# A change to a kernel

A Trainium2 kernel in raw Bass. Each change is traced through the code before it is run; then its result is given, and at the end why.

## The inputs

From the reference program:

~~~python
kernel_name = 'mk_pixart_resid_d2_seqx_r4_68aa6a'
~~~

The reference program's inputs, by name, type and shape:

~~~text
x: float32 [16, 256, 256]
cond_1024: float32 [16, 256]
ctx_1024: float32 [16, 256, 256]
L0_xcond_W: float32 [256, 256]
L0_xcond_U: float32 [256, 256]
L0_ffn_Win: float32 [256, 64]
L0_ffn_bin_: float32 [64]
L0_ffn_W1: float32 [64, 16]
L0_ffn_b1: float32 [64, 16]
L0_ffn_W2: float32 [64, 16]
L0_ffn_b2: float32 [64]
L0_ffn_Wout: float32 [64, 256]
L0_ffn_bout: float32 [256]
L1_xcond_attn1_wq: float32 [256, 1024]
L1_xcond_attn1_wk: float32 [256, 1024]
L1_xcond_attn1_wv: float32 [256, 1024]
L1_xcond_attn1_wo: float32 [1024, 256]
L1_xcond_attn1_bo: float32 [256]
L1_xcond_attn2_wq: float32 [256, 1024]
L1_xcond_attn2_wk: float32 [256, 1024]
L1_xcond_attn2_wv: float32 [256, 1024]
L1_xcond_attn2_wo: float32 [1024, 256]
L1_xcond_attn2_bo: float32 [256]
L1_xcond_ff_w1: float32 [256, 2048]
L1_xcond_ff_b1: float32 [2048]
L1_xcond_ff_w2: float32 [1024, 256]
L1_xcond_ff_b2: float32 [256]
L1_xcond_norm1_w: float32 [256, 512]
L1_xcond_norm1_b: float32 [512]
L1_xcond_norm2_w: float32 [256, 512]
L1_xcond_norm2_b: float32 [512]
L1_xcond_norm3_w: float32 [256, 512]
L1_xcond_norm3_b: float32 [512]
L1_ffn_router_w: float32 [8, 256]
L1_ffn_wg: float32 [8, 256, 1024]
L1_ffn_wu: float32 [8, 256, 1024]
L1_ffn_wd: float32 [8, 1024, 256]
~~~

## The kernel

This version passes the check below. Parts that the changes do not touch are left out, as marked.

~~~python
from contextlib import ExitStack, contextmanager
import concourse.bass as bass
from concourse import mybir
ALU = mybir.AluOpType
ACT = mybir.ActivationFunctionType
AX = mybir.AxisListType
# ... lines 7 to 12 stand in the diff
        self.base, self.n = start, 0
        engine_tallies.append(self)
    def next(self, more=1):
        self.n += more
        return self.base + self.n
    def now(self):
        return self.base + self.n
@contextmanager
def repeat(eng, times, tallies, per):
    before = [(t, t.base, t.n) for t in tallies]
    with eng.Fori(0, times) as i:
        for t, base, n in before:
# ... lines 25 to 27 left out
        for t, base, n in before:
            assert t.n == per.get(t, 0), (t.n, per.get(t, 0), tallies.index(t))
    for t, base, n in before:
        t.base, t.n = base, n + times * per.get(t, 0)
def build(nc, x_in, cond_in, ctx_in, L0W, L0U, Win, bin_, W1, b1, W2, b2, Wout, bout,
          wq1, wk1, wv1, wo1, bo1, wq2, wk2, wv2, wo2, bo2, ffw1, ffb1, ffw2, ffb2,
          n1w, n1b, n2w, n2b, n3w, n3b, router_w, wg, wu, wd, out):
    B, S, D = x_in.shape
    DK = D // P
    BT = S // P
    GB = 2
    G = B // GB
    GT = GB * BT
    GS = GB * S
    NT = B * BT
    M = Win.shape[1]
    INNER = W1.shape[1]
    DI = wq1.shape[1]
    DH = 64
# ... lines 47 to 49 left out
    E = router_w.shape[0]
    NFE = wg.shape[2] // P
    CAP = int(1.25 * B * S / E)
    ET = CAP // P
    EH = CAP // 2
    SLOTS = E * CAP
    BLOCKS = SLOTS // P
    EPS = 1e-5
    assert GS == 512 and 2 * M == P and CAP % P == 0 and EH <= 512 and E % 2 == 0
    fac2_dram = nc.dram_tensor("cond_rows", [B, D], F32).ap()
    x3n_dram = nc.dram_tensor("x3_normed_rows", [B * S, D], F32).ap()
    CUTS = 2 * HP + NF
    NR = 3
    two = range(2)
    cut_tiles = nc.dram_tensor("cut_tiles", [CUTS, P, 4 * DK * P], F32).ap()
    with ExitStack() as ctx:
        def sb(name, shape, dt=F32):
            return ctx.enter_context(nc.sbuf_tensor(name, shape, dt))
        def sem(name):
            return ctx.enter_context(nc.semaphore(name))
        bank = [ctx.enter_context(nc.psum_tensor(f"bank{i}", [P, 512], F32)) for i in range(8)]
        attn = sb("attn", [P, NT * D])
        parts = sb("parts", [P, 30208], F32R)
        F_SIZE = 6144
        arena = sb("arena", [P, F_SIZE])
        xgs = [sb("xg", [P, GT, D]), sb("xg2", [P, GT, D])]
# ... lines 76 to 81 left out
        ident = sb("ident", [P, P])
        ones = sb("ones", [P, P])
        upper = sb("upper", [P, P])
# ... lines 85 to 101 left out
        warm = sb("warm", [P, 2 * G])
# ... lines 103 to 109 left out
        slot_token = sb("slot_token", [P, BLOCKS], U32)
        slot_weight = sb("slot_weight", [P, BLOCKS])
        def carve(tensor, sizes):
            at, views = 0, []
            for n in sizes:
                views.append(tensor[:, at:at + n])
                at += n
            assert at <= tensor.shape[1], at
            return views
# ... lines 119 to 131 left out
        def as_f32(ap):
            return ap.bitcast(F32)
# ... lines 134 to 276 left out
            def _(act):
                mine = []
                tr, fac, sd = Tally(mine), Tally(mine), Tally(mine)
                def turned():
                    act.wait_ge(tr_done, tr.next(2))
                    act.activation(nT[:, 1, :], bank[1][:, :], ACT.Copy).then_inc(hT_act, 1)
                def scores(g, more):
                    for j in range(2):
                        act.wait_ge(fac_done, fac.next())
                        act.activation(th[:, 2 * j:2 * j + 2, :], bank[2 + j][:, :], ACT.Tanh).then_inc(tanh_ready, 1)
                    if more:
                        turned()
                    for b in range(GB):
                        act.wait_ge(s_done, sd.next())
                        act.activation(attn[:, bass.ds((GT * g + b * DK) * D, DK * D)], bank[4 + b][:, :], ACT.Copy)
                turned()
                with repeat(act, G - 1, mine, {tr: 2, fac: 2, sd: 2}) as g:
                    scores(g, True)
                scores(G - 1, False)
# ... lines 296 to 347 left out
            def _(dve):
                mine = []
                own, rs, tr, x0, x1 = (Tally(mine) for _ in range(5))
                xl = (x0, x1)
                def group(p):
                    dve.wait_ge(x_loaded[p], xl[p].next(16))
                    layer_norm_stats(dve, ALL, lambda t: xbuf[p][:, t, :], own, dve_own, var_ready)
                    layer_norm_apply(dve, ALL, lambda t: xbuf[p][:, t, :], lambda t: hat[:, t, :], rs, rstd_ready, hat_ready)
                def turned():
                    dve.wait_ge(tr_done, tr.next(2))
                    dve.tensor_copy(nT[:, 0, :], bank[0][:, :]).then_inc(hT_dve, 1)
                def pair():
                    group(0)
                    turned()
                    group(1)
                    turned()
                group(0)
                dve.wait_ge(tc_done, 1)
                dve.tensor_copy(condT[:, :, :], bank[0][:, 0:DK * B].rearrange("p (k b) -> p k b", k=DK)).then_inc(tc_copied, 1)
                dve.tensor_copy(routerT[:, :, :], bank[0][:, 64:64 + DK * E].rearrange("p (k e) -> p k e", k=DK)).then_inc(tc_copied, 1)
                dve.wait_ge(f2_done, 1)
                dve.tensor_copy(fac2_nat, bank[7][0:B, 0:D]).then_inc(f2_copied, 1)
                turned()
                group(1)
                turned()
                with repeat(dve, G // 2 - 1, mine, {own: 2 * (GT + 2), rs: 2, tr: 4, x0: 16, x1: 16}) as i:
                    pair()
# ... lines 375 to 378 left out
        raw_in = [sem(f"raw_in{i}") for i in range(4)]
        raw_hi = sem("raw_hi")
        raw_lo = sem("raw_lo")
# ... lines 382 to 386 left out
        raw = [t[:, :, :].rearrange("p t d -> p (t d)") for t in (xg, z, hat, ctx_nat)]
        pieces = []
# ... lines 389 to 397 left out
            def _(sp):
                for n, w in enumerate((n1w, n2w, n3w)):
                    sp.dma_start(normw[n], kd(w)).then_inc(normw_loaded, 16)
                for j, (src, _, _) in enumerate(pieces):
                    if j >= 4:
                        sp.wait_ge(raw_lo, j - 3)
                    dst = raw[j % 4] if len(src.shape) == 2 else raw[j % 4].rearrange("p (h n) -> p h n", h=4)
                    sp.dma_start(dst, src).then_inc(raw_in[j % 4], 16)
            @block.gpsimd
            def _(pool):
                for j, (_, hi, lo) in enumerate(pieces):
                    pool.wait_ge(raw_hi, j + 1)
                    pool.tensor_tensor(lo, raw[j % 4], as_f32(hi), ALU.subtract).then_inc(raw_lo, 1)
            @block.tensor
            def _(pe):
                pe.wait_ge(normw_loaded, 16 * 3)
                for n in range(3):
                    for c in range(2 * DK):
                        for k in range(DK):
                            o = (n * 2 * DK + c) * B
                            last = pe.matmul(bank[6][:, o:o + B], normw[n][:, k, c * P:(c + 1) * P], condT[:, k, :],
                                             start=(k == 0), stop=(k == DK - 1))
                last.then_inc(emb_done, 1)
# ... lines 421 to 549 left out
        RINGS = 4
# ... lines 551 to 558 left out
        def flat(t):
            return t[:, :, :].rearrange("p t d -> p (t d)")
# ... lines 561 to 565 left out
            return s <= 5 or 8 <= s <= 12 or s >= 15 and s != SL - 2
        def qk_bank(s):
# ... lines 568 to 573 stand in the diff
                def load_tile(n):
                    g, r = divmod(n, PER)
# ... lines 576 to 582 left out
                    sp.dma_start(as_f32(tile_flat[n % NR]), cut_tiles[i]).then_inc(tile_loaded[n % NR], 16)
# ... lines 584 to 620 left out
            def _(pool):
                mine = []
# ... lines 623 to 643 left out
                def x2_power():
                    for l in two:
                        part = slice(2 * BT * l, 2 * BT * (l + 1))
                        pool.wait_ge(varB_ready, var.next())
                        pool.tensor_tensor(x2_rstd[:, part], x2_var[:, part], minus_half[:, :], ALU.pow).then_inc(x2_scaled, 1)
                def slots(g):
# ... lines 650 to 661 left out
                    for q in range(2, 4):
# ... lines 663 to 665 left out
                        zl, xl = z[:, BT * l:BT * (l + 1), :], xgs[g % 2][:, BT * l:BT * (l + 1), :]
                        add_bias(xl, xl, FFB2).then_inc(pool_own, 1)
                        pool.wait_ge(pool_own, 2 * g + l + 1)
                        pool.tensor_tensor(zl, zl, xl, ALU.add).then_inc(x_taken, 1)
# ... lines 670 to 673 left out
                ctx_lo(0)
                x2_power()
# ... lines 676 to 681 stand in the diff
                    act.wait_ge(ctx_turned, DK * g + k + 1)
                    act.activation(ctxT[:, k, :], bank[6][:, :], ACT.Copy).then_inc(ctx_saved, 1)
                def hi_ctx(g):
                    for k in range(DK):
                        act.wait_ge(ctx_saved, DK * g + k + 1)
                        act.activation(ctx_p[0][:, k, :], ctxT[:, k, :], ACT.Copy).then_inc(ctx_hi, 1)
                def turned_x1(g, l):
                    act.wait_ge(x1_turned, 2 * g + l + 1)
                    act.activation(nTB[:, :, l * S:(l + 1) * S], bank[7][:, :].rearrange("p (k n) -> p k n", k=DK),
                                   ACT.Copy).then_inc(x1T_saved, 1)
# ... lines 692 to 724 left out
                def exps(g, s, u):
                    N = SL * g + s
# ... lines 727 to 815 left out
                for g in range(G):
# ... lines 817 to 819 left out
                    if g < G - 1:
# ... lines 821 to 826 stand in the diff
            def _(pe):
                def turn_tiles(src, k, b):
# ... lines 829 to 837 left out
                def l0_out(g, l):
# ... lines 839 to 842 left out
                    for t in range(BT):
                        for k in range(DK):
                            at = ((GB * g + l) * DK + k) * D
# ... lines 846 to 905 left out
                def proj_v(m, t, b, o):
                    q, pairs = divmod(m, HP // 2)
                    a, at = q // 2, lane_of(q) * S + t * P
# ... lines 909 to 914 left out
                def scores(g, s):
                    N = SL * g + s
                    for t in range(BT):
                        for n, (i, j) in enumerate(PASSES):
                            for u in two:
                                rows = slice(u * DH, (u + 1) * DH)
# ... lines 921 to 954 left out
                def slot(g, s):
                    N = SL * g + s
# ... lines 957 to 1092 left out
            def _(dve):
# ... lines 1094 to 1176 left out
                def slot(g, s):
                    N = SL * g + s
# ... lines 1179 to 1407 left out
                g = G - 1
                add_x3(g, 1)
# ... lines 1410 to 1500 stand in the diff
                for j in range(TURNED):
                    last = pe.transpose(bank[4][:, j * P:(j + 1) * P],
                                        wm.rearrange("p t e -> p (t e)")[:, j * P:(j + 1) * P], ident[:, :])
# ... lines 1504 to 1529 stand in the diff
                def link(ins):
# ... lines 1531 to 1541 stand in the diff
                dve.wait_ge(exp_lg, 1)
                link(dve.tensor_reduce(lsum, ex, AX.X, ALU.add))
# ... lines 1544 to 1559 left out
                dve.tensor_tensor(tmp, oh1, over_e(top_w[:, 0, :]), ALU.mult)
                link(dve.tensor_tensor(tmp2, oh2, over_e(top_w[:, 1, :]), ALU.mult))
# ... lines 1562 to 1598 stand in the diff
                link(dve.tensor_tensor(ge, wm, over_t(thr[:, :]), ALU.is_gt))
# ... lines 1600 to 1640 stand in the diff
                    dve.tensor_reduce(by_c(place)[:, c, :], tmp2, AX.X, ALU.add)
                    link(dve.tensor_tensor(cand, onehot, keep, ALU.mult))
                    link(dve.tensor_reduce(by_token[:, c, :], cand, AX.X, ALU.add))
                link(dve.scalar_tensor_tensor(place, kept, -float(SLOTS), place, ALU.mult, ALU.add))
                link(dve.tensor_scalar(place, place, float(SLOTS), None, ALU.add))
                link(dve.tensor_scalar(block_of, place, 1.0 / P, -(P / 2 - 0.5) / P, ALU.mult, ALU.add))
# ... lines 1647 to 1673 stand in the diff
        gu_cut = sem("gu_cut")
        down_hi = sem("down_hi")
        down_cut = sem("down_cut")
# ... lines 1677 to 1684 left out
        down_done = sem("down_done")
        eo_saved = [sem(f"eo_saved{t}") for t in range(ET)]
        eo_added = sem("eo_added")
        raw_gu, raw_down, x_e = carve(attn, [4 * PIECE, 2 * PIECE, ET * D])
        x_e = x_e.rearrange("p (t d) -> p t d", t=ET)
# ... lines 1690 to 1699 left out
        with nc.Block() as block:
            @block.sync
            def _(sp):
                sources = (wg.rearrange("e (k p) n -> p (e k) n", p=P), wu.rearrange("e (k p) n -> p (e k) n", p=P),
                           wd.rearrange("e (f p) n -> p (e f) n", p=P))
                def load_gu(e):
                    for n in range(2):
                        sp.dma_start(raw_gu[:, n * 2 * PIECE:(n + 1) * 2 * PIECE].rearrange("p (k n) -> p k n", k=DK),
                                     sources[n][:, e * DK:(e + 1) * DK, :]).then_inc(gu_loaded, 16)
# ... lines 1709 to 1720 stand in the diff
                def gather(e):
# ... lines 1722 to 1733 stand in the diff
                def cut_next(e):
                    for j in (1, 3):
                        pool.wait_ge(gu_hi, 4 * e + j + 1)
                        pool.tensor_tensor(piece(gu_p[1], j), piece(raw_gu, j), as_f32(piece(gu_p[0], j)),
                                           ALU.subtract).then_inc(gu_cut, 1)
# ... lines 1739 to 1750 stand in the diff
                    cut_next(e)
                    scatter(e)
                scatter(E - 1)
                pool.wait_ge(eo_added, 16 * ET * E)
            @block.scalar
            def _(act):
                mine = []
# ... lines 1758 to 1762 left out
                def expert(e, more):
# ... lines 1764 to 1775 left out
                    if e:
                        act.wait_ge(eo_added, 16 * ET * e)
                    for t in (1, 3):
                        act.wait_ge(down_done, dn.next(2))
                        act.activation(eo_tile[t], bank[DOWN[t]][:, 0:D], ACT.Copy,
                                       scale=slot_weight[:, e * ET + t:e * ET + t + 1]).then_inc(eo_saved[t], 1)
# ... lines 1782 to 1785 left out
            @block.tensor
            def _(pe):
# ... lines 1788 to 1802 stand in the diff
                            pe.wait_ge(eo_saved[t], e)
                    for u in range(UPS):
# ... lines 1805 to 1813 left out
                                                     start=(k == 0 and m == 0), stop=(k == DK - 1 and m == 2))
                        last.then_inc(up_done, 1)
# ... lines 1816 to 1823 stand in the diff
                            for m, (i, j) in enumerate(PASSES):
# ... lines 1825 to 1828 left out
                        last.then_inc(down_done, 1)
# ... lines 1830 to 1835 left out
            def _(dve):
                mine = []
# ... lines 1838 to 1843 left out
                def expert(e, more):
# ... lines 1845 to 1853 left out
                    if more:
                        for j in (0, 2):
                            dve.wait_ge(gu_hi, gh.next(1 if j == 0 else 2))
                            dve.tensor_tensor(piece(gu_p[1], j), piece(raw_gu, j), as_f32(piece(gu_p[0], j)),
                                              ALU.subtract).then_inc(gu_cut, 1)
                        gh.next()
                        lo_xT()
                    if e:
                        dve.wait_ge(eo_added, 16 * ET * e)
                    for t in (0, 2, 4):
                        dve.wait_ge(down_done, dn.next(2 if t else 1))
# ... lines 1865 to 1870 stand in the diff
_INS = ['x', 'cond_1024', 'ctx_1024', 'L0_xcond_W', 'L0_xcond_U', 'L0_ffn_Win', 'L0_ffn_bin_', 'L0_ffn_W1',
# ... lines 1872 to 1887 left out
    args.append(nc.dram_tensor("out_dram", inputs["x"].shape, F32, kind="ExternalOutput").ap())
# ... lines 1889 to 1891 left out
~~~

## The check

Each version is built for the chip and then run in the instruction-level simulator with its race detector on. The run must end, and the outputs must be finite and agree with the reference within bounds. A version can fail by a data race, a semaphore race, a deadlock, NaN or inf, wrong values, a read of memory that it has not written, or a refusal by the build. The simulator fills memory that was never written with NaN and refuses most reads of bytes that still belong to an earlier tile.

## Change 1, to the kernel above

~~~diff
--- before.py
+++ after.py
@@ -7,6 +7,7 @@
 F32 = mybir.dt.float32
 F32R = mybir.dt.float32r
 U32 = mybir.dt.uint32
+BF16 = mybir.dt.bfloat16
 P = 128
 class Tally:
     def __init__(self, engine_tallies, start=0):
@@ -568,6 +569,106 @@
             return bank[2] if s == 1 else bank[4]
         def up_bank(u):
             return (u - 1) % 4 if u else 4
+        r_own = sem("r_own")
+        shifted_lg = sem("shifted_lg")
+        exp_lg = sem("exp_lg")
+        masks_ready = sem("masks_ready")
+        counted = sem("counted")
+        part_ready = sem("part_ready")
+        iota_set = sem("iota_set")
+        pre_done = sem("pre_done")
+        place_ready = sem("place_ready")
+        inverted = sem("inverted")
+        slots_ready = sem("slots_ready")
+        expert_cut = carve(parts, [2 * DK * NFE * P] * 2 + [NFE * D] * 2 + [DK * CAP] * 2 + [NFE * CAP] * 2)
+        gu_p, down_p, xT_p, act_p = (expert_cut[2 * i:2 * i + 2] for i in range(4))
+        first_cut = sem("first_cut")
+        PIECE = 1024
+        first = [(w[0, k * P:(k + 1) * P, :], *(part[:, (n * DK + k) * PIECE:(n * DK + k + 1) * PIECE] for part in gu_p))
+                 for n, w in enumerate((wg, wu)) for k in range(DK)]
+        (prob, eqm, cand, oh1, oh2, wm, memb, ge, keep, first_t, by_e, run, turned, iota_e, slot_e, tmp, tmp2, iota100,
+         ex, less_t) = [c.rearrange("p (t e) -> p t e", t=NT) for c in carve(arena, [NT * E] * 20)]
+        INT = mybir.dt.int32
+        xg2 = flat(xgs[1])
+        expert_i = xg2[:, 0:NT * E].bitcast(INT).rearrange("p (t e) -> p t e", t=NT)
+        token_i = xg2[:, 256:256 + NT].bitcast(INT)
+        token_f = xg2[:, 288:288 + NT]
+        top_p, top_w = (xg2[:, 320 + 64 * i:384 + 64 * i].rearrange("p (c t) -> p c t", c=2) for i in two)
+        by_token = xg2[:, 448:448 + 4 * NT].rearrange("p (c t) -> p c t", c=4)
+        thr, part, room = (xg2[:, 576 + E * i:576 + E * (i + 1)] for i in range(3))
+        thr_q, flag_q, passed, *_ = (xg2[:, 600 + i:601 + i] for i in range(8))
+        trial, chosen, counted_here, base, *held = (xg2[:, 4 * i:4 * i + 4] for i in range(6))
+        powers = [xg2[:, 32 + 4 * i:36 + 4 * i] for i in range(3)]
+        quarters = xg2[:, 48:51]
+        iota_i = xg2[:, 640:640 + P].bitcast(INT)
+        iota_row = xg2[:, 768:768 + P]
+        place, block_of = (xg2[:, 896 + 64 * i:960 + 64 * i] for i in two)
+        by_c = lambda v: v.rearrange("p (c t) -> p c t", c=2)
+        SPARE_T = (CAP + P) // P
+        spare = xg2[:, 608:608 + E]
+        spare_rank = tmp[:, 0:SPARE_T, :]
+        PLACED = 2 * NT
+        SPARES = E * SPARE_T
+        BATCH = 8
+        RING_A = 5
+        at_row = [act_p[0][:, r * BATCH * P:(r + 1) * BATCH * P].rearrange("p (n m) -> p n m", n=BATCH) for r in range(RING_A)]
+        spare_row = [attn[:, NT * 2 * BLOCKS + k * E * P // 2:NT * 2 * BLOCKS + (k + 1) * E * P // 2].bitcast(BF16).rearrange(
+            "p (e m) -> p e m", e=E) for k in range(SPARE_T)]
+        spare_part = xg2[:, 616:616 + SPARE_T].bitcast(BF16).rearrange("p (k w) -> p k w", w=2)
+        at_block = attn[:, 0:PLACED * 2 * BLOCKS].rearrange("p (n w b) -> p n w b", n=PLACED, w=2)
+        hot = attn[:, 5632:5632 + NT * BLOCKS].rearrange("p (n b) -> p n b", n=NT)
+        by_slot = attn[:, 7168:7168 + BLOCKS]
+        less = less_t.rearrange("p t e -> p (t e)")[:, 0:P]
+        TURNED = NT * E // P
+        assert P % E == 0 and NT * E % P == 0
+        wm_turned, scratch = (c.rearrange("p t e -> p (t e)") for c in (cand, turned))
+        at_least = [c.rearrange("p t e -> p (t e)") for c in (ge, keep, run, ex)]
+        same_expert, pick = scratch[:, 0:P], scratch[:, P:P + E]
+        consts_set = sem("consts_set")
+        wm_ready = sem("wm_ready")
+        wm_turned_ready = sem("wm_turned_ready")
+        part_q_ready = sem("part_q_ready")
+        counted_q = sem("counted_q")
+        thr_found = sem("thr_found")
+        thr_turned = sem("thr_turned")
+        def in_order(v):
+            return v.rearrange("p t e -> p (t e)").rearrange("p (e t) -> p t e", e=E)
+        def over_e(v):
+            return v.unsqueeze(2).to_broadcast([P, NT, E])
+        def over_t(v):
+            return v.unsqueeze(1).to_broadcast([P, NT, E])
+        TINY = 2.0 ** -126
+        ROUND = 1.5 * 2.0 ** 23
+        LEAPS = (32, 8, 2)
+        QUARTERINGS = 11
+        COUNTS = len(LEAPS) + 1 + QUARTERINGS + 1
+        def routing_iotas(pool):
+            pool.iota(expert_i[:, :, :], [[0, NT], [1, E]], base=0, channel_multiplier=0).then_inc(iota_set, 1)
+            pool.iota(token_i[:, :], [[P, NT]], base=0, channel_multiplier=1).then_inc(iota_set, 1)
+            pool.iota(iota_i, [[1, P]], base=0, channel_multiplier=0).then_inc(iota_set, 1)
+        def routing_constants(dve):
+            dve.wait_ge(iota_set, 3)
+            dve.tensor_copy(iota_row, iota_i)
+            dve.tensor_copy(token_f[:, :], token_i[:, :])
+            dve.tensor_copy(iota_e, expert_i[:, :, :]).then_inc(consts_set, 1)
+            dve.wait_ge(consts_set, 1)
+            dve.tensor_scalar(iota100, iota_e, 100.0, None, ALU.add)
+            dve.tensor_tensor(less, upper[:, :], ones[:, :], ALU.subtract)
+            dve.memset(first_t, 1.0).then_inc(consts_set, 1)
+            dve.tensor_reduce(pick, ident[:, :].rearrange("p (a b) -> p b a", b=E), AX.X, ALU.add).then_inc(consts_set, 1)
+            dve.wait_ge(consts_set, 3)
+            dve.memset(first_t.rearrange("p t e -> p (t e)").rearrange("p (e t) -> p e t", e=E)[:, :, 0:1], 0.0)
+            dve.tensor_copy(same_expert.rearrange("p (a b) -> p a b", b=E), pick.unsqueeze(1).to_broadcast([P, P // E, E]))
+            for i, leap in enumerate(LEAPS[1:] + (1,)):
+                for j in range(4):
+                    dve.memset(powers[i][:, j:j + 1], 2.0 ** (leap * j))
+            for j in range(4):
+                dve.memset(trial[:, j:j + 1], TINY * 2.0 ** (LEAPS[0] * j))
+            for j in range(3):
+                dve.memset(quarters[:, j:j + 1], 0.25 * (j + 1))
+            for k in range(SPARE_T):
+                dve.memset(spare_part[:, k, 0:1], float(k))
+                dve.tensor_copy(spare_part[:, k, 1:2], token_f[:, 0:1])
         with nc.Block() as block:
             @block.sync
             def _(sp):
@@ -676,6 +777,7 @@
                 for g in range(G):
                     slots(g)
                 power(every)
+                routing_iotas(pool)
             @block.scalar
             def _(act):
                 def turned_ctx(g, k):
@@ -821,6 +923,7 @@
                         act.activation(warm[:, 2 * g + 1:2 * g + 2], ones[:, 0:1], ACT.Exp)
                         begin(g + 1)
                     else:
+                        act.activation(warm[:, 2 * g + 1:2 * g + 2], ones[:, 0:1], ACT.Exp)
                         turned_x3(g, 0, 2)
                         turned_x3(g, 1, 3)
             @block.tensor
@@ -1410,91 +1513,20 @@
                 added().then_inc(x3_ready, 1)
                 stats_of(range(GT), of(z))
                 apply_to(range(GT), of(z), of(ctx_nat), x3_normed)
+                routing_constants(dve)
                 save_logits(g, 3)
-        r_own = sem("r_own")
-        shifted_lg = sem("shifted_lg")
-        exp_lg = sem("exp_lg")
-        masks_ready = sem("masks_ready")
-        counted = sem("counted")
-        part_ready = sem("part_ready")
-        iota_set = sem("iota_set")
-        pre_done = sem("pre_done")
-        place_ready = sem("place_ready")
-        inverted = sem("inverted")
-        slots_ready = sem("slots_ready")
-        expert_cut = carve(parts, [2 * DK * NFE * P] * 2 + [NFE * D] * 2 + [DK * CAP] * 2 + [NFE * CAP] * 2)
-        gu_p, down_p, xT_p, act_p = (expert_cut[2 * i:2 * i + 2] for i in range(4))
-        PIECE = 1024
-        first = [(w[0, k * P:(k + 1) * P, :], *(part[:, (n * DK + k) * PIECE:(n * DK + k + 1) * PIECE] for part in gu_p))
-                 for n, w in enumerate((wg, wu)) for k in range(DK)]
-        first += [(wd[0, j * 512:(j + 1) * 512, :].rearrange("(h p) n -> p h n", p=P),
-                   *(part[:, j * PIECE:(j + 1) * PIECE] for part in down_p)) for j in range(2)]
-        (prob, eqm, cand, oh1, oh2, wm, memb, ge, keep, tot, run_a, run_b, rank, iota_e, slot_e, tmp, tmp2, iota100,
-         ex, above) = [c.rearrange("p (t e) -> p t e", t=NT) for c in carve(arena, [NT * E] * 20)]
-        INT = mybir.dt.int32
-        xg2 = flat(xgs[1])
-        expert_i = xg2[:, 0:NT * E].bitcast(INT).rearrange("p (t e) -> p t e", t=NT)
-        token_i = xg2[:, 256:256 + NT].bitcast(INT)
-        token_f = xg2[:, 288:288 + NT]
-        top_p, top_w = (xg2[:, 320 + 64 * i:384 + 64 * i].rearrange("p (c t) -> p c t", c=2) for i in two)
-        by_token = xg2[:, 448:448 + 4 * NT].rearrange("p (c t) -> p c t", c=4)
-        thr, part, room = (xg2[:, 576 + E * i:576 + E * (i + 1)] for i in range(3))
-        thr_q, sel_q, trial_q, below_q, part_q, flag_q, *step_q = (xg2[:, 600 + i:601 + i] for i in range(8))
-        iota_i = xg2[:, 640:640 + P].bitcast(INT)
-        iota_row = xg2[:, 768:768 + P]
-        place, block_of = (xg2[:, 896 + 64 * i:960 + 64 * i] for i in two)
-        by_c = lambda v: v.rearrange("p (c t) -> p c t", c=2)
-        SPARE_T = (CAP + P) // P
-        spare = xg2[:, 608:608 + E]
-        spare_rank = tmp[:, 0:SPARE_T, :]
-        PLACED = 2 * NT
-        SPARES = E * SPARE_T
-        RING_A = 8
-        at_row = [arena[:, 5120 + r * P:5120 + (r + 1) * P] for r in range(RING_A)]
-        at_block = attn[:, 0:PLACED * 3 * BLOCKS].rearrange("p (n w b) -> p n w b", n=PLACED, w=3)
-        by_slot = attn[:, PLACED * 3 * BLOCKS:PLACED * 3 * BLOCKS + BLOCKS]
-        TURNED = NT * E // P
-        assert P % E == 0 and NT * E % P == 0
-        wm_turned, ge_turned, scratch = (c.rearrange("p t e -> p (t e)") for c in (cand, run_a, rank))
-        same_expert, pick = scratch[:, 0:P], scratch[:, P:P + E]
-        wm_ready = sem("wm_ready")
-        wm_turned_ready = sem("wm_turned_ready")
-        part_q_ready = sem("part_q_ready")
-        counted_q = sem("counted_q")
-        thr_found = sem("thr_found")
-        thr_turned = sem("thr_turned")
-        def over_e(v):
-            return v.unsqueeze(2).to_broadcast([P, NT, E])
-        def over_t(v):
-            return v.unsqueeze(1).to_broadcast([P, NT, E])
-        HALVINGS = 23
-        DOUBLINGS = (64, 32, 16, 8, 4, 2, 1)
-        TINY = 2.0 ** -126
-        ROUND = 1.5 * 2.0 ** 23
-        COUNTS = 1 + len(DOUBLINGS) + HALVINGS
         with nc.Block() as block:
-            @block.gpsimd
-            def _(pool):
-                pool.iota(expert_i[:, :, :], [[0, NT], [1, E]], base=0, channel_multiplier=0).then_inc(iota_set, 1)
-                pool.iota(token_i[:, :], [[P, NT]], base=0, channel_multiplier=1).then_inc(iota_set, 1)
-                pool.iota(iota_i, [[1, P]], base=0, channel_multiplier=0).then_inc(iota_set, 1)
-                for j, (_, hi, lo) in enumerate(first):
-                    pool.wait_ge(raw_hi, len(pieces) + j + 1)
-                    pool.tensor_tensor(lo, raw[j % 4], as_f32(hi), ALU.subtract).then_inc(raw_lo, 1)
             @block.sync
             def _(sp):
                 for j, (src, _, _) in enumerate(first):
-                    if j >= 4:
-                        sp.wait_ge(raw_lo, len(pieces) + j - 3)
-                    dst = raw[j % 4] if len(src.shape) == 2 else raw[j % 4].rearrange("p (h n) -> p h n", h=4)
-                    sp.dma_start(dst, src).then_inc(raw_in[j % 4], 16)
+                    sp.dma_start(raw[j], src).then_inc(raw_in[j], 16)
             @block.scalar
             def _(act):
                 act.wait_ge(shifted_lg, 1)
                 act.activation(ex, tmp, ACT.Exp).then_inc(exp_lg, 1)
                 for j, (_, hi, _) in enumerate(first):
-                    act.wait_ge(raw_in[j % 4], 16 * (len(pieces[j % 4::4]) + j // 4 + 1))
-                    act.activation(hi, raw[j % 4], ACT.Copy).then_inc(raw_hi, 1)
+                    act.wait_ge(raw_in[j], 16 * (len(pieces[j::4]) + 1))
+                    act.activation(hi, raw[j], ACT.Copy).then_inc(raw_hi, 1)
             @block.tensor
             def _(pe):
                 pe.wait_ge(wm_ready, 1)
@@ -1504,26 +1536,29 @@
                 last.then_inc(wm_turned_ready, 1)
                 for n in range(COUNTS):
                     pe.wait_ge(part_q_ready, n + 1)
-                    pe.matmul(bank[n % 2][:, 0:1], same_expert, part_q[:, :], start=True, stop=True).then_inc(counted_q, 1)
+                    pe.matmul(bank[n % 2][:, 0:4], same_expert, counted_here, start=True, stop=True).then_inc(counted_q, 1)
                 pe.wait_ge(thr_found, 1)
                 pe.transpose(bank[5][:, 0:P], thr_q[:, 0:1].to_broadcast([P, P]), ident[:, :]).then_inc(thr_turned, 1)
                 pe.wait_ge(part_ready, 1)
                 pe.matmul(bank[6][:, 0:E], ones[:, :], part[:, :], start=True, stop=True).then_inc(counted, 1)
                 for n, mask in enumerate((eqm, keep)):
-                    pe.wait_ge(masks_ready, n + 1)
-                    src = mask.rearrange("p t e -> p (t e)")
-                    pe.matmul(bank[2][:, 0:NT * E], upper[:, :], src, start=True, stop=True)
-                    pe.matmul(bank[3][:, 0:NT * E], ones[:, :], src, start=True, stop=True).then_inc(pre_done, 1)
-                for n in range(SPARES):
-                    e, k = divmod(n, SPARE_T)
-                    pe.wait_ge(place_ready, n + 1)
-                    pe.matmul(bank[6][:, e:e + 1], at_row[n % RING_A], token_f[:, k:k + 1], start=(n == 0),
-                              stop=(n == SPARES - 1), skip_group_check=True).then_inc(inverted, 1)
-                for n in range(PLACED):
-                    at = SPARES + n
-                    pe.wait_ge(place_ready, at + 1)
-                    pe.matmul(bank[7][:, 0:3 * BLOCKS], at_row[at % RING_A], at_block[:, n].rearrange("p w b -> p (w b)"),
-                              start=(n == 0), stop=(n == PLACED - 1)).then_inc(inverted, 1)
+                    pe.wait_ge(masks_ready, 2 * n + 1)
+                    pe.matmul(bank[2 + n][:, 0:NT * E], less, mask.rearrange("p t e -> p (t e)"), start=True, stop=False)
+                    pe.wait_ge(masks_ready, 2 * n + 2)
+                    pe.matmul(bank[2 + n][:, 0:NT * E], ones[:, :], in_order(run), start=False, stop=True).then_inc(pre_done, 1)
+                for k in range(SPARE_T):
+                    pe.wait_ge(place_ready, k + 1)
+                    for e in range(E):
+                        last = pe.matmul(bank[4][:, 2 * e:2 * e + 2], spare_row[k][:, e, :], spare_part[:, k, :],
+                                         start=(k == 0 and e == 0), stop=(k == SPARE_T - 1 and e == E - 1), skip_group_check=True)
+                    last.then_inc(inverted, 1)
+                for n in range(PLACED // BATCH):
+                    pe.wait_ge(place_ready, SPARE_T + n + 1)
+                    for m in range(BATCH):
+                        last = pe.matmul(bank[7][:, 0:2 * BLOCKS], as_f32(at_row[n % RING_A][:, m, :]),
+                                         at_block[:, n * BATCH + m].rearrange("p w b -> p (w b)"),
+                                         start=(n == 0 and m == 0), stop=(n == PLACED // BATCH - 1 and m == BATCH - 1))
+                    last.then_inc(inverted, 1)
             @block.vector
             def _(dve):
                 steps = [0]
@@ -1531,11 +1566,6 @@
                     ins.then_inc(r_own, 1)
                     steps[0] += 1
                     dve.wait_ge(r_own, steps[0])
-                dve.wait_ge(iota_set, 3)
-                dve.tensor_copy(iota_row, iota_i)
-                dve.tensor_copy(iota_e, expert_i[:, :, :])
-                link(dve.tensor_copy(token_f[:, :], token_i[:, :]))
-                dve.tensor_scalar(iota100, iota_e, 100.0, None, ALU.add)
                 lmax, lsum, lrec, first = (by_token[:, i, :] for i in range(4))
                 link(dve.tensor_reduce(lmax, logits[:, :, :], AX.X, ALU.max))
                 dve.tensor_tensor(tmp, logits[:, :, :], over_e(lmax), ALU.subtract).then_inc(shifted_lg, 1)
@@ -1562,37 +1592,47 @@
                 link(dve.tensor_tensor(tmp, tmp, tmp2, ALU.add))
                 link(dve.scalar_tensor_tensor(tmp, tmp, TINY, tmp, ALU.is_ge, ALU.mult))
                 dve.scalar_tensor_tensor(wm, memb, -1.0, tmp, ALU.add, ALU.add).then_inc(wm_ready, 1)
-                link(dve.tensor_reduce(pick, ident[:, :].rearrange("p (a b) -> p b a", b=E), AX.X, ALU.add))
-                dve.tensor_copy(same_expert.rearrange("p (a b) -> p a b", b=E), pick.unsqueeze(1).to_broadcast([P, P // E, E]))
                 dve.wait_ge(wm_turned_ready, 1)
                 link(dve.tensor_copy(wm_turned, bank[4][:, 0:NT * E]))
                 counts = [0]
-                def enough(dst, by=1.0, meanwhile=None):
-                    dve.tensor_scalar(ge_turned, wm_turned, trial_q[:, 0:1], 0.0, ALU.is_ge, ALU.add,
-                                      accum_out=part_q[:, :]).then_inc(part_q_ready, 1)
+                def count(js):
+                    for j in js:
+                        last = dve.tensor_scalar(at_least[j], wm_turned, trial[:, j:j + 1], 0.0, ALU.is_ge, ALU.add,
+                                                 accum_out=counted_here[:, j:j + 1])
+                    last.then_inc(part_q_ready, 1)
                     counts[0] += 1
-                    if meanwhile is not None:
-                        meanwhile()
+                def counted_of(js):
                     dve.wait_ge(counted_q, counts[0])
-                    link(dve.tensor_scalar(dst[:, :], bank[(counts[0] - 1) % 2][:, 0:1], float(CAP), by, ALU.is_ge, ALU.mult))
-                dve.memset(thr_q[:, :], TINY)
-                link(dve.memset(trial_q[:, :], TINY))
-                enough(flag_q)
-                for k in DOUBLINGS:
-                    link(dve.tensor_scalar(trial_q[:, :], thr_q[:, :], 2.0 ** k, None, ALU.mult))
-                    enough(sel_q, 2.0 ** k - 1.0)
-                    link(dve.tensor_scalar(sel_q[:, :], sel_q[:, :], 1.0, None, ALU.add))
-                    link(dve.tensor_tensor(thr_q[:, :], thr_q[:, :], sel_q[:, :], ALU.mult))
-                link(dve.tensor_scalar(step_q[0][:, :], thr_q[:, :], 0.5, None, ALU.mult))
-                link(dve.tensor_tensor(trial_q[:, :], thr_q[:, :], step_q[0][:, :], ALU.add))
-                for k in range(HALVINGS):
-                    now, then = step_q[k % 2], step_q[1 - k % 2]
-                    def next_step():
-                        link(dve.tensor_scalar(then[:, :], now[:, :], 0.5, None, ALU.mult))
-                        dve.tensor_tensor(below_q[:, :], thr_q[:, :], then[:, :], ALU.add)
-                    enough(sel_q, now[:, 0:1], next_step)
-                    dve.tensor_tensor(trial_q[:, :], below_q[:, :], sel_q[:, :], ALU.add)
-                    link(dve.tensor_tensor(thr_q[:, :], thr_q[:, :], sel_q[:, :], ALU.add))
+                    return bank[(counts[0] - 1) % 2][:, js[0]:js[-1] + 1]
+                link(dve.memset(counted_here, 0.0))
+                for i, js in enumerate((range(0, 4), range(1, 4), range(1, 4), range(1, 2))):
+                    n = slice(js[-1] + 1 - len(js) if i else 1, js[-1] + 1)
+                    count(js)
+                    link(dve.tensor_copy(chosen[:, 0:1], trial[:, 0:1]))
+                    got = counted_of(js)
+                    if i == 0:
+                        dve.tensor_scalar(flag_q, got[:, 0:1], float(CAP), 1.0, ALU.is_ge, ALU.mult)
+                        got = got[:, 1:4]
+                    link(dve.scalar_tensor_tensor(chosen[:, n], got, float(CAP), trial[:, n], ALU.is_ge, ALU.mult))
+                    link(dve.tensor_reduce(thr_q, chosen[:, 0:n.stop], AX.X, ALU.max))
+                    if i < 3:
+                        link(dve.tensor_scalar(trial, powers[i], thr_q, None, ALU.mult))
+                link(dve.tensor_scalar(held[0][:, 0:3], quarters, thr_q, None, ALU.mult))
+                link(dve.tensor_scalar(trial[:, 0:3], held[0][:, 0:3], thr_q, None, ALU.add))
+                for i in range(QUARTERINGS + 1):
+                    now, then = held[i % 2], held[1 - i % 2]
+                    last = i == QUARTERINGS
+                    js = range(1 if last else 3)
+                    count(js)
+                    if not last:
+                        link(dve.tensor_scalar(then[:, 0:3], now[:, 0:3], 0.5 if i == QUARTERINGS - 1 else 0.25, None, ALU.mult))
+                        link(dve.tensor_scalar(base[:, 0:3], then[:, 0:3], thr_q, None, ALU.add))
+                    link(dve.tensor_scalar(chosen[:, 0:len(js)], counted_of(js), float(CAP), 0.0, ALU.is_ge, ALU.add,
+                                           accum_out=passed))
+                    if not last:
+                        dve.scalar_tensor_tensor(trial[:, 0:3], now[:, 0:1].to_broadcast([P, 3]), passed, base[:, 0:3],
+                                                 ALU.mult, ALU.add)
+                    link(dve.scalar_tensor_tensor(thr_q, now[:, 0:1], passed, thr_q, ALU.mult, ALU.add))
                 dve.tensor_tensor(thr_q[:, :], thr_q[:, :], flag_q[:, :], ALU.mult).then_inc(thr_found, 1)
                 dve.wait_ge(thr_turned, 1)
                 link(dve.tensor_copy(thr[:, :], bank[5][:, 0:E]))
@@ -1600,41 +1640,26 @@
                 dve.tensor_reduce(part[:, :], ge.rearrange("p t e -> p e t"), AX.X, ALU.add).then_inc(part_ready, 1)
                 dve.wait_ge(counted, 1)
                 dve.tensor_scalar(room[:, :], bank[6][:, 0:E], -1.0, float(CAP), ALU.mult, ALU.add)
-                def before(n):
-                    flat = lambda b: bank[b][:, 0:NT * E].rearrange("p (t e) -> p t e", t=NT)
+                def rank_of(n):
+                    dve.tensor_tensor_scan(run.rearrange("p t e -> p (t e)"), first_t.rearrange("p t e -> p (t e)"),
+                                           by_e.rearrange("p t e -> p (t e)"), 0.0, ALU.mult, ALU.add).then_inc(masks_ready, 1)
                     dve.wait_ge(pre_done, n + 1)
-                    dve.tensor_copy(tot, flat(3))
-                    link(dve.tensor_copy(run_a, flat(3)))
-                    a, b = run_a, run_b
-                    shift = 1
-                    while shift < NT:
-                        dve.tensor_copy(b[:, 0:shift, :], a[:, 0:shift, :])
-                        link(dve.tensor_tensor(b[:, shift:NT, :], a[:, shift:NT, :], a[:, 0:NT - shift, :], ALU.add))
-                        a, b = b, a
-                        shift *= 2
-                    link(dve.tensor_tensor(a, a, tot, ALU.subtract))
-                    link(dve.tensor_tensor(rank, a, flat(2), ALU.add))
+                    return bank[2 + n][:, 0:NT * E].rearrange("p (t e) -> p t e", t=NT)
                 dve.tensor_tensor(eqm, wm, over_t(thr[:, :]), ALU.is_equal).then_inc(masks_ready, 1)
-                before(0)
-                link(dve.tensor_tensor(tmp, rank, over_t(room[:, :]), ALU.is_lt))
+                link(dve.tensor_tensor(in_order(by_e), wm, over_t(thr[:, :]), ALU.is_equal))
+                link(dve.tensor_tensor(tmp, rank_of(0), over_t(room[:, :]), ALU.is_lt))
                 link(dve.tensor_tensor(tmp, tmp, eqm, ALU.mult))
                 dve.tensor_tensor(keep, ge, tmp, ALU.add).then_inc(masks_ready, 1)
-                before(1)
+                link(dve.tensor_tensor(in_order(by_e), ge, tmp, ALU.add))
+                rank = rank_of(1)
                 link(dve.scalar_tensor_tensor(slot_e, iota_e, float(CAP), rank, ALU.mult, ALU.add))
+                dve.scalar_tensor_tensor(spare_rank, rank[:, 0:SPARE_T, :], -1.0,
+                                         token_f[:, 0:SPARE_T].unsqueeze(2).to_broadcast([P, SPARE_T, E]), ALU.mult, ALU.add)
                 link(dve.tensor_tensor(slot_e, slot_e, keep, ALU.mult))
-                link(dve.scalar_tensor_tensor(spare_rank, rank[:, 0:SPARE_T, :], -1.0,
-                                              token_f[:, 0:SPARE_T].unsqueeze(2).to_broadcast([P, SPARE_T, E]), ALU.mult, ALU.add))
                 link(dve.scalar_tensor_tensor(spare_rank, keep[:, 0:SPARE_T, :], float(SLOTS), spare_rank, ALU.mult, ALU.add))
-                rows = 0
-                def row(at):
-                    nonlocal rows
-                    if rows >= RING_A:
-                        dve.wait_ge(inverted, rows - RING_A + 1)
-                    dve.tensor_scalar(at_row[rows % RING_A], iota_row, at, None, ALU.is_equal).then_inc(place_ready, 1)
-                    rows += 1
-                for e in range(E):
-                    for k in range(SPARE_T):
-                        row(spare_rank[:, k, e:e + 1])
+                for k in range(SPARE_T):
+                    dve.tensor_tensor(spare_row[k], iota_row.unsqueeze(1).to_broadcast([P, E, P]),
+                                      spare_rank[:, k, :].unsqueeze(2).to_broadcast([P, E, P]), ALU.is_equal).then_inc(place_ready, 1)
                 kept = by_token[:, 0:2, :].rearrange("p c t -> p (c t)")
                 for c, onehot in enumerate((oh1, oh2)):
                     link(dve.tensor_tensor(tmp2, onehot, slot_e, ALU.mult))
@@ -1647,27 +1672,36 @@
                 link(dve.tensor_scalar(block_of, block_of, ROUND, None, ALU.add))
                 link(dve.tensor_scalar(block_of, block_of, -ROUND, None, ALU.add))
                 link(dve.scalar_tensor_tensor(place, block_of, -float(P), place, ALU.mult, ALU.add))
-                hot = at_block[:, :, 2, :]
-                link(dve.tensor_tensor(hot, iota_row[:, 0:BLOCKS].unsqueeze(1).to_broadcast([P, PLACED, BLOCKS]),
-                                       block_of.unsqueeze(2).to_broadcast([P, PLACED, BLOCKS]), ALU.is_equal))
+                token_1 = by_token[:, 2, :]
+                link(dve.tensor_scalar(token_1, token_f, 1.0, None, ALU.add))
                 for c in range(2):
                     mine = slice(c * NT, (c + 1) * NT)
-                    dve.tensor_tensor(at_block[:, mine, 0, :], hot[:, mine, :],
-                                      token_f.unsqueeze(2).to_broadcast([P, NT, BLOCKS]), ALU.mult)
-                    dve.tensor_tensor(at_block[:, mine, 1, :], hot[:, mine, :],
-                                      top_w[:, c, :].unsqueeze(2).to_broadcast([P, NT, BLOCKS]), ALU.mult)
-                for n in range(PLACED):
-                    row(place[:, n:n + 1])
-                dve.wait_ge(inverted, SPARES + PLACED)
-                link(dve.tensor_copy(spare, bank[6][:, 0:E]))
-                placed = lambda w: bank[7][:, w * BLOCKS:(w + 1) * BLOCKS]
-                dve.tensor_copy(slot_weight[:, :], placed(1))
-                link(dve.tensor_scalar(by_slot, placed(2), -1.0, 1.0, ALU.mult, ALU.add))
-                link(dve.tensor_tensor(by_slot.rearrange("p (e t) -> p e t", e=E), by_slot.rearrange("p (e t) -> p e t", e=E),
-                                       spare.unsqueeze(2).to_broadcast([P, E, ET]), ALU.mult))
-                link(dve.tensor_tensor(by_slot, by_slot, placed(0), ALU.add))
-                dve.tensor_copy(slot_token[:, :], by_slot).then_inc(slots_ready, 1)
-        x_in_e = sem("x_in_e")
+                    if c:
+                        dve.wait_ge(inverted, SPARE_T)
+                    link(dve.tensor_tensor(hot, iota_row[:, 0:BLOCKS].unsqueeze(1).to_broadcast([P, NT, BLOCKS]),
+                                           block_of[:, mine].unsqueeze(2).to_broadcast([P, NT, BLOCKS]), ALU.is_equal))
+                    dve.tensor_tensor(at_block[:, mine, 0, :], hot,
+                                      token_1.unsqueeze(2).to_broadcast([P, NT, BLOCKS]), ALU.mult)
+                    link(dve.tensor_tensor(at_block[:, mine, 1, :], hot,
+                                           top_w[:, c, :].unsqueeze(2).to_broadcast([P, NT, BLOCKS]), ALU.mult))
+                    for n in range(c * NT // BATCH, (c + 1) * NT // BATCH):
+                        if n >= RING_A:
+                            dve.wait_ge(inverted, SPARE_T + n - RING_A + 1)
+                        dve.tensor_tensor(at_row[n % RING_A], iota_row.unsqueeze(1).to_broadcast([P, BATCH, P]),
+                                          place[:, n * BATCH:(n + 1) * BATCH].unsqueeze(2).to_broadcast([P, BATCH, P]),
+                                          ALU.is_equal).then_inc(place_ready, 1)
+                dve.wait_ge(inverted, SPARE_T)
+                by_part = bank[4][:, 0:2 * E].rearrange("p (e w) -> p e w", w=2)
+                link(dve.tensor_scalar(spare, by_part[:, :, 0], float(P), 1.0, ALU.mult, ALU.add))
+                link(dve.tensor_tensor(spare, spare, by_part[:, :, 1], ALU.add))
+                dve.wait_ge(inverted, SPARE_T + PLACED // BATCH)
+                token_sum = bank[7][:, 0:BLOCKS]
+                dve.tensor_copy(slot_weight[:, :], bank[7][:, BLOCKS:2 * BLOCKS])
+                link(dve.scalar_tensor_tensor(by_slot.rearrange("p (e t) -> p e t", e=E),
+                                              token_sum.rearrange("p (e t) -> p e t", e=E), 0.0,
+                                              spare.unsqueeze(2).to_broadcast([P, E, ET]), ALU.is_equal, ALU.mult))
+                dve.scalar_tensor_tensor(slot_token[:, :], token_sum, -1.0, by_slot, ALU.add, ALU.add).then_inc(slots_ready, 1)
+        x_in_e = [sem(f"x_in_e{t}") for t in range(ET)]
         gu_loaded = sem("gu_loaded")
         down_loaded = sem("down_loaded")
         gu_hi = sem("gu_hi")
@@ -1709,12 +1743,13 @@
                 def load_down(e):
                     sp.dma_start(raw_down.rearrange("p (f n) -> p f n", f=NFE),
                                  sources[2][:, e * NFE:(e + 1) * NFE, :]).then_inc(down_loaded, 16)
+                load_down(0)
                 load_gu(1)
-                load_down(1)
-                for e in range(2, E):
-                    sp.wait_ge(gu_cut, 4 * (e - 1))
-                    load_gu(e)
-                    sp.wait_ge(down_cut, e - 1)
+                for e in range(1, E):
+                    if e > 1:
+                        sp.wait_ge(gu_cut, 4 * (e - 1))
+                        load_gu(e)
+                    sp.wait_ge(down_cut, e)
                     load_down(e)
             @block.gpsimd
             def _(pool):
@@ -1722,12 +1757,12 @@
                     for t in range(ET):
                         n = e * ET + t
                         pool.indirect_dma_start(x_e[:, t, :], None, x3n_dram[:, :],
-                                                bass.IndirectOffsetOnAxis(ap=slot_token[:, n:n + 1], axis=0)).then_inc(x_in_e, 16)
+                                                bass.IndirectOffsetOnAxis(ap=slot_token[:, n:n + 1], axis=0)).then_inc(x_in_e[t], 16)
                 def scatter(e):
+                    if e:
+                        pool.wait_ge(eo_added, 16 * ET * e)
                     for t in range(ET):
                         n = e * ET + t
-                        if n:
-                            pool.wait_ge(eo_added, 16 * n)
                         pool.wait_ge(eo_saved[t], e + 1)
                         pool.indirect_dma_start(out_rows, bass.IndirectOffsetOnAxis(ap=slot_token[:, n:n + 1], axis=0),
                                                 eo_tile[t], None, compute_op=ALU.add).then_inc(eo_added, 16)
@@ -1739,12 +1774,16 @@
                     pool.wait_ge(turned_e, e + 2)
                     if e + 2 < E:
                         gather(e + 2)
+                    cut_down(e + 1)
+                def cut_down(e):
                     pool.wait_ge(down_loaded, 16 * (e + 1))
-                    pool.wait_ge(down_done, ET * (e + 1))
+                    if e:
+                        pool.wait_ge(down_done, ET * e)
                     pool.tensor_tensor(down_p[0], raw_down, ones[:, 0:1].to_broadcast([P, NFE * D]), ALU.mult).then_inc(down_hi, 1)
                     pool.wait_ge(down_hi, e + 1)
                     pool.tensor_tensor(down_p[1], raw_down, as_f32(down_p[0]), ALU.subtract).then_inc(down_cut, 1)
                 gather(0)
+                cut_down(0)
                 pool.wait_ge(turned_e, 1)
                 gather(1)
                 for e in range(E - 1):
@@ -1788,15 +1827,19 @@
                 mine = []
                 xl, xc, gc, dc, ac = (Tally(mine) for _ in range(5))
                 def turn():
-                    pe.wait_ge(x_in_e, xl.next(16 * ET))
-                    for c in range(DK * ET):
-                        k, t = c // ET, c % ET
-                        last = pe.transpose(bank[4 + c // 4][:, (c % 4) * P:(c % 4 + 1) * P], x_e[:, t, k * P:(k + 1) * P],
-                                            ident[:, :])
+                    n = xl.next(16)
+                    for t in range(ET):
+                        pe.wait_ge(x_in_e[t], n)
+                        for k in range(DK):
+                            c = k * ET + t
+                            last = pe.transpose(bank[4 + c // 4][:, (c % 4) * P:(c % 4 + 1) * P], x_e[:, t, k * P:(k + 1) * P],
+                                                ident[:, :])
                     last.then_inc(turned_e, 1)
                 def expert(e, cut_here, more):
                     if cut_here:
                         pe.wait_ge(gu_cut, gc.next(4))
+                    else:
+                        pe.wait_ge(first_cut, len(first))
                     pe.wait_ge(xT_cut, xc.next(3))
                     if e:
                         for t in range(ET):
@@ -1816,8 +1859,7 @@
                     for t in range(ET):
                         if t == 0:
                             pe.wait_ge(act_cut, ac.next())
-                            if cut_here:
-                                pe.wait_ge(down_cut, dc.next())
+                            pe.wait_ge(down_cut, dc.next())
                         for f in range(NFE):
                             if t == 0 and f == NFE - 1:
                                 pe.wait_ge(act_cut, ac.next(2))
@@ -1865,6 +1907,9 @@
                         n = e * ET + t
                         dve.tensor_scalar(eo_tile[t], bank[DOWN[t]][:, 0:D], slot_weight[:, n:n + 1], None,
                                           ALU.mult).then_inc(eo_saved[t], 1)
+                dve.wait_ge(raw_hi, len(pieces) + len(first))
+                for j, (_, hi, lo) in enumerate(first):
+                    dve.tensor_tensor(lo, raw[j], as_f32(hi), ALU.subtract).then_inc(first_cut, 1)
                 lo_xT()
                 for e in range(E):
                     expert(e, e < E - 1)
~~~

### Trace

1. Hunks in order.
 - Adds BF16.
 - Moves the routing names ahead of the attention block and adds `routing_iotas` and `routing_constants`. The new views lie in `arena`, `xg2`, `attn` and `act_p[0]`.
 - Pool calls the iotas at its end. ACT gets one more warm Exp. DVE calls the constants before `save_logits(g, 3)`.
 - `first` shrinks to four pieces, and their low parts move to DVE in the expert block (`first_cut`).
 - PE routing: four-column counts, rank by two accumulated matmuls, batched placement (banks 0-7).
 - DVE routing: quartering search, scan, bf16 spare rows, token+1 encoding.
 - Expert block: `x_in_e` per tile, `load_down(0)`, `cut_down`, scatters no longer chained inside an expert.

2. Sizes. `place` of 64 columns gives NT=32. P=128 and the spacing of `expert_i` and `token_i` give NT*E=256, so E=8. CAP = int(1.25*4096/8) = 640, ET=5, BLOCKS=40, SPARE_T=6, PLACED=64. With DK=2 and PIECE=1024, NFE=8 and D=256. `parts` needs 8192+4096+2560+10240 = 25088 of 30208 columns. `act_p[0]` has 5120, exactly RING_A 5 times 1024. `arena` uses 20*256 = 5120 of 6144.

3. `xg2` overlaps. `trial` through `held` take 0-23, `powers` 32-43, `quarters` 48-50, all inside `expert_i` (0-255). Could the memsets destroy it too early? `iota_e` is copied with `.then_inc(consts_set, 1)`, and the memsets follow `wait_ge(consts_set, 3)`. `flag_q` 601, `passed` 602, `spare` 608-615, `spare_part` 616-621 and `iota_i` 640 are disjoint.

4. The last group uses `xgs[1]`, the same bytes as `xg2`. Pool's last read there is `pool.tensor_tensor(zl, zl, xl, ALU.add).then_inc(x_taken, 1)`; the iotas come after `power(every)` on the same queue, and the iotas' increments gate DVE. Other readers of `xgs[1]` stand in omitted lines. `arena` is likewise written by DVE while ACT may still run `turned_x3` and PE the last logits. The carving of `arena` for attention is left out, so no collision can be shown; the feed-forward of group 7 must have finished before `x3_ready`.

5. Constants. `first_t` is all 1, then 0 at t=0 of every expert in (e t) order, after the wait for 3. `pick` is complete before `same_expert` reads it. Token bits in `spare_part` are at most 127 and k at most 5, exact in bf16.

6. Counting. PE runs COUNTS = 3+1+11+1 = 16. DVE calls `count` 4 + 12 = 16 times. Call 1 writes all four sums and signals on the last; PE writes bank 0, and DVE waits for 1 and reads bank 0. Call 2 uses bank 1, call 16 bank 1. Each new count follows a linked read of the old bank, so neither bank nor `counted_here` is overwritten early.

7. Search arithmetic. The first trials are 2^-126, 2^-94, 2^-62, 2^-30. The powers 2^(8j), 2^(2j), then 2^1 add up to 24+6+1 = 31, leaving no gap below the next leap. For i=0 `n` is 1:4 and `got[:, 1:4]` matches; for i=3 `n` is 1:2. Quartering: step 1/4 at i=0, 2^-22 at i=10, which halves to 2^-23 at i=11. That is all 23 mantissa bits. `passed` sums 0 to 3 flags, and `trial` = base + now*passed agrees with the new `thr_q`.

8. Rank. Does `less` = upper - ones give the former exclusive rank? The scan is inclusive over t. Its sum over partitions gives tokens through column t; subtracting the column total and adding the `upper` product gives the old value. `in_order(run)` restores the (t e) column order. `masks_ready` goes 1, 2 for `eqm`, 3, 4 for `keep`; PE waits 2n+1 and 2n+2. `run` and `by_e` are rewritten only after `pre_done` 1. One start and one accumulating matmul per bank fit the `has_written` rule that the Trainium skill's PSUM page states.

9. Spare rows. `spare_row` covers attn 2560-5631, and `at_block` for c=1 covers 2560-5119. The overlap is closed by `if c: dve.wait_ge(inverted, SPARE_T)`, that is 6, reached after all spare matmuls. `hot` is 5632-6911, `by_slot` 7168-7207. In bank 4 the only start is at k=0, e=0; it clears the bank's bits, so e=1..7 overwrite at k=0 and add afterwards.

10. Placement. Batches n=0..3 belong to c=0, n=4..7 to c=1. At n=5 DVE waits for 6+5-5+1 = 7, which says batch 0 has been read; at n=7 it waits for 9. PE waits for 7 to 14, and DVE ends on 14. Both f32 operands match through `as_f32`. An empty slot sums to 0 and becomes 0 - 1 + (token+1); an occupied one becomes its token.

11. First expert's low parts. ACT raises `raw_hi` by four, and DVE waits for `len(pieces) + len(first)`. PE's expert 0 waits for `first_cut` 4 before its gate matmuls. Any later reuse of the raw buffers by ACT after `up_done` is behind that. The removed Pool wait on `raw_lo` served a ring deeper than four; there are now four pieces for four buffers.

12. Down weights. `load_down(0)` gives 16, and `cut_down(0)` gives `down_cut` 1. SP waits for e before load e. `cut_down(1)` waits for 32 loaded and `down_done` 5. PE takes one `down_cut` per expert, 1 to 8. No circular wait: cut 0 needs only its load.

13. Gathers. Each tile has its own semaphore, awaited at 16, 32 and so on; gather(1) follows `turned_e` 1. Transpose c=9 is still the last issued, and banks 4-6 are unchanged.

14. Scatters. Five accumulating DMAs of one expert may now be in flight. The Trainium skill's DMA page warns that an accumulate reads and writes later, so overlapping rows lose updates. Real tokens appear once per expert. Empty slots in two tiles share `spare[p, e]`, but they carry weight 0 and that row is not kept by the expert, so a lost update loses only zero. Would the detector object? With 8192 assignments for 5120 slots, experts average 1024 against 640, so empty slots in two tiles are improbable. If it judges by the whole `out_rows`, it would object; no printed line settles that. Across experts `pool.wait_ge(eo_added, 16 * ET * e)` orders them, and its total of 80e counts every DMA.

15. Weighing. Arithmetic, counts and reuse all close. The riskiest new access is the unchained scatter-add, covered by distinct rows within an expert and the per-expert `eo_added` wait; next is the early write of `arena`. The forecast is a pass, with a data race as the main alternative.

Verdict before the run: it passes the check (chance of passing: 73 in 100).

### Result

The version failed with a data race.

~~~text
RaceCondition: Single-core race (core 0)
READ(out_dram) without proper synchronization with prior op WRITE(out_dram) that updates eo_added to 112, but this READ only waited on eo_added >= 80. Both are SDMA packets (numbered per (queue, engine) ring, over the whole run, in the order their producers registered them): prior is packet #26 on SWDGE queue 0 (qPoolDynamic) engine 12; current is packet #27 on SWDGE queue 0 (qPoolDynamic) engine 12: same ring (engine 12), but no packet from #26 up to (not including) #27 carries DMB, and a bit on the later packet itself orders nothing before it. Remedy: DMB on the earlier packet (or one betwee [cut]
Prior Instruction I-33543 :  PL DMACopy out=[dt.float32@out_dram_set:[[256, 4096], [1, 256]]] in=[dt.float32@hat_set+256:[[1024, 128], [1, 256]], dt.uint32@slot_token_set+6:[[40, 128], [1, 1]], R[Pool_last_index_33541]] queue=qPoolDynamic mode=Copy oob_is_err=True cce_op=AluOpType.add single_packet=False ant_dge_precooked=False  update:S[eo_added]+=16
Current Instruction I-33547 :  PL DMACopy out=[dt.float32@out_dram_set:[[256, 4096], [1, 256]]] in=[dt.float32@hat_set+512:[[1024, 128], [1, 256]], dt.uint32@slot_token_set+7:[[40, 128], [1, 1]], R[Pool_last_index_33545]] queue=qPoolDynamic mode=Copy oob_is_err=True cce_op=AluOpType.add single_packet=False ant_dge_precooked=False  update:S[eo_added]+=16
~~~

## Trying a fix

The prior DMA reads `slot_token` column 6 and raises `eo_added` to 112 = 16*7: expert 1, t=1. The current one reads column 7: t=2. It has waited only for 80 = 16*5*1, the new wait `if e:` at the head of `scatter`, so nothing orders its accumulate's read after the earlier write; sharing engine 12's ring does not. Step 14 saw this chance and set it aside as improbable. In the printed encoding, empty slots of one expert at one partition take the same `spare` row, so tiles 1 and 2 likely both name it; zero weight does not remove the access. A repair is to make each accumulate land before the next is issued. Restoring the wait for 16*n inside the loop does so within and across experts. The gathers write separate `x_e` tiles and need no such chain.

~~~diff
--- before.py
+++ after.py
@@ -1760,8 +1760,8 @@
                                                 bass.IndirectOffsetOnAxis(ap=slot_token[:, n:n + 1], axis=0)).then_inc(x_in_e[t], 16)
                 def scatter(e):
-                    if e:
-                        pool.wait_ge(eo_added, 16 * ET * e)
                     for t in range(ET):
                         n = e * ET + t
+                        if n:
+                            pool.wait_ge(eo_added, 16 * n)
                         pool.wait_ge(eo_saved[t], e + 1)
                         pool.indirect_dma_start(out_rows, bass.IndirectOffsetOnAxis(ap=slot_token[:, n:n + 1], axis=0),
~~~

Before scatter n, exactly n DMAs have each added 16, so the wait for 16*n covers every earlier write; column 7 now waits for 112. Each wait depends only on scatters already issued, so it adds no cycle. The final 16*ET*E and the waits of ACT and DVE keep their counts, and no space changes. The main risk is a fault in a later expert or a wrong routed value that this stop hid; a pass is likely. Chance of passing: 88 in 100.

The patched version passed the check.

The run confirms that the restored wait clears the reported pair and that no further fault stops the check; the patched version was not run on a chip. The patch cures the fault for the check. It gives up the overlap of scatters inside an expert, a part of the change. No other printed place needs mending.

## Why change 1 failed

The Trainium skill's DMA page gives the deciding rule: an accumulate reads its destination and writes it later, and nothing holds the bytes in between. Within one ring a read after an earlier write is not ordered either, so the earlier DMA's completion must be awaited. Before the change, `if n: pool.wait_ge(eo_added, 16 * n)` stood before every scatter and, for each but the first, gave that order.

The empty slots carry weight 0 and a row that this expert did not keep. By the code a lost update there loses only zero, so a chip's values should survive (not run).

On a chip. Only the checker objects to this; by the code and the pages no harm to the result on a chip follows (not run).

The trace in hindsight. Step 14 stated the rule and saw that empty slots in two tiles share a row, then set the case aside because "experts average 1024 against 640, so empty slots in two tiles are improbable". An average bounds no single expert: nothing printed balances the routing. The code itself provides for underfilled experts through `spare.unsqueeze(2).to_broadcast([P, E, ET])`. Two empty slots on one partition, in different tiles, are enough for an overlap.

Step 14 also argued from the values, while the check fails on unordered access even if the value added is zero. Step 15 then claimed cover by "distinct rows within an expert", which does not fit the shared spare row of step 14. The patched version passes with the wait back in the tile loop.

Step 11 misnames one removed line: the wait on `raw_lo` stood on the sync engine (`sp.wait_ge(raw_lo, len(pieces) + j - 3)`), while Pool raised that semaphore. This does not touch the failure.

To carry over. When a change removes the completion wait between accumulating scatters into one tensor, check whether any two can name the same row, including padding or zero-weight rows, and do not rule that out by an average load. A harmless value does not make the access ordered for the race check.
